# A change to a kernel

A Trainium2 kernel in Tile. Each change is traced through the code before it is run; then its result is given, and at the end why.

## The inputs

From the reference program:

~~~python
kernel_name = 'mk_macaron_d2_jaxref_r4_8c5c6d'
~~~

The reference program's inputs, by name, type and shape:

~~~text
L0_attn_x: float32 [8, 512, 256]
L0_attn_wq: float32 [256, 256]
L0_attn_wk: float32 [256, 256]
L0_attn_wv: float32 [256, 256]
L0_attn_in_proj_w: float32 [768, 256]
L0_attn_in_proj_b: float32 [768]
L0_attn_out_w: float32 [256, 256]
L0_attn_out_b: float32 [256]
L0_ffn_Wg: float32 [256, 8]
L0_ffn_W1: float32 [8, 256, 1024]
L0_ffn_b1: float32 [8, 1024]
L0_ffn_W2: float32 [8, 1024, 256]
L0_ffn_b2: float32 [8, 256]
L1_attn_w_q: float32 [16, 256, 64]
L1_attn_w_k: float32 [16, 256, 64]
L1_attn_w_v: float32 [16, 256, 64]
L1_attn_w_o: float32 [1024, 256]
L1_ffn_gate_w: float32 [16, 256]
L1_ffn_w1: float32 [16, 256, 128]
L1_ffn_w2: float32 [16, 128, 256]
L1_ffn_w3: float32 [16, 256, 128]
L1_ffn_ws1: float32 [256, 256]
L1_ffn_ws2: float32 [256, 256]
L1_ffn_ws3: float32 [256, 256]
~~~

## The kernel

This version passes the check below. Parts that the changes do not touch are left out, as marked.

~~~python
from contextlib import ExitStack
import numpy as np
import concourse.bass as bass
import concourse.tile as tile
from concourse import mybir
from concourse.masks import make_identity
F32 = mybir.dt.float32
BF16 = mybir.dt.bfloat16
I32 = mybir.dt.int32
AF = mybir.ActivationFunctionType
ALU = mybir.AluOpType
AX = mybir.AxisListType
PSUM = bass.MemoryType.PSUM
DRAM = bass.MemoryType.DRAM
P = 128
B, S, D = 8, 512, 256
NT = B * S
TT = NT // P
DC = D // P
QT = S // P
# ... lines 21 to 23 left out
ST = K0 // P
FC = FF // P
H0, HD0 = 16, 16
NEG = -1.0e30
# ... lines 28 to 30 left out
CH = 512
def bc(ap, axis, n):
    shape = list(ap.shape)
    shape.insert(axis, n)
    return ap.unsqueeze(axis).to_broadcast(shape)
class Kernel:
    def __init__(self, ctx, tc, w):
        self.tc, self.nc, self.w = tc, tc.nc, w
        nc = self.nc
        self.const = const = ctx.enter_context(tc.tile_pool(name="const", bufs=1))
# ... lines 41 to 46 left out
        self.ident = const.tile([P, P], F32, name="ident")
# ... lines 48 to 66 left out
        nc.gpsimd.iota(iota_i, pattern=[[1, P]], base=0, channel_multiplier=0)
        self.iota = const.tile([P, P], F32, name="iota")
        nc.vector.tensor_copy(self.iota, iota_i)
        tok_i = const.tile([P, TT], I32, name="tok_i")
        nc.gpsimd.iota(tok_i, pattern=[[P, TT]], base=0, channel_multiplier=1)
# ... lines 72 to 80 left out
        mv = pool.tile([P, TT, 2], F32, name="mv")
        rstd = pool.tile([P, TT], F32, name="rstd")
        G = 8
# ... lines 84 to 103 left out
        mv, rstd = stats
# ... lines 105 to 111 left out
            tp = psum.tile([P, CH], F32, name="tp", tag=tag, bufs=bufs)
# ... lines 113 to 115 left out
    def evict(self, out, in_, n):
        if n % 2:
            self.nc.scalar.copy(out, in_)
        else:
            self.nc.vector.tensor_copy(out, in_)
# ... lines 121 to 123 left out
    def _ffn0(self, ctx, n):
# ... lines 125 to 127 left out
        psum = ctx.enter_context(tc.tile_pool(name=f"f0p_{n}", bufs=2, space=PSUM))
# ... lines 129 to 142 left out
        with tc.tile_pool(name=f"f0ln_{n}", bufs=3) as lnp:
# ... lines 144 to 146 left out
                xn = lnp.tile([P, QT, D], F32, name="xn")
                xnT = lnp.tile([P, DC, CH], F32, name="xnT")
# ... lines 149 to 160 left out
        rt = ctx.enter_context(tc.tile_pool(name=f"f0r_{n}", bufs=1))
        shape = [P, E0, TT]
# ... lines 163 to 182 left out
            pp = psum.tile([P, 2, E0 * TT], F32, name="pp", tag="rt", bufs=1)
# ... lines 184 to 216 left out
        rows = rt.tile([P, E0, TT, 2 * ST], F32, name="rows")
# ... lines 218 to 223 left out
        for e in range(E0):
            nc.vector.tensor_tensor(
                rows[:, e, :, 0:ST], hot[:, e * TT : e * TT + TT, :], bc(self.tokid, 2, ST), ALU.mult
            )
        nc.vector.tensor_tensor(two, hot, bc(s.rearrange("p e t -> p (e t)"), 2, ST), ALU.mult)
        idx = pool.tile([P, E0, ST], I32, name="idx")
        gate = pool.tile([P, E0, ST], F32, name="gate")
        act = ctx.enter_context(tc.tile_pool(name=f"f0a_{n}", bufs=2))
        def indices(e):
            ps = psum.tile([P, 2 * ST], F32, name="psI", tag="psI", bufs=1)
            for tb in range(TT // 8):
                hot_lo = act.tile([P, 8, P], F32, name="hot_lo")
                nc.vector.tensor_tensor(
                    hot_lo, bc(lo[:, e, tb * 8 : tb * 8 + 8], 2, P), bc(self.iota, 1, 8), ALU.is_equal
                )
                for i in range(8):
                    t = tb * 8 + i
                    nc.tensor.matmul(
                        ps, lhsT=hot_lo[:, i, :], rhs=rows[:, e, t, :],
# ... lines 243 to 245 left out
            nc.vector.tensor_scalar(gate[:, e, :], ps[:, ST : 2 * ST], 0.5, None, ALU.mult)
        def gather(e):
            exT = act.tile([P, DC, K0], F32, name="exT")
            for h in range(ST // QT):
                ex = act.tile([P, QT, D], F32, name="ex", bufs=3)
                for i in range(QT):
                    st = h * QT + i
                    nc.gpsimd.indirect_dma_start(
                        out=ex[:, i, :], out_offset=None, in_=xn_d[:, :],
                        in_offset=bass.IndirectOffsetOnAxis(ap=idx[:, e, st : st + 1], axis=0),
                        bounds_check=NT - 1, oob_is_err=True,
                    )
                for c in range(DC):
                    tp = psum.tile([P, CH], F32, name="tp", tag="tp")
                    for i in range(QT):
                        nc.tensor.transpose(tp[:, i * P : i * P + P], ex[:, i, c * P : c * P + P], self.ident)
                    nc.vector.tensor_copy(exT[:, c, h * CH : h * CH + CH], tp)
            return exT
# ... lines 264 to 269 left out
        def expert(e, exT, w1, w2):
            for h in range(K0 // CH):
                hid = act.tile([P, FC, CH], F32, name="hid")
                for f in range(FC):
                    hp = psum.tile([P, CH], F32, name="hp", tag="h")
                    for c in range(DC):
                        nc.tensor.matmul(
                            hp, lhsT=w1[:, c, f * P : f * P + P], rhs=exT[:, c, h * CH : h * CH + CH],
                            start=(c == 0), stop=(c == DC - 1),
                        )
                    nc.scalar.activation(hid[:, f, :], hp, AF.Gelu, bias=b1[:, e, f : f + 1])
                for i in range(QT):
                    st = h * QT + i
                    op = psum.tile([P, D], F32, name="op", tag="o")
# ... lines 284 to 289 left out
                    ob = act.tile([P, D], F32, name="ob", bufs=4)
                    nc.vector.tensor_scalar(ob, op, gate[:, e, st : st + 1], None, ALU.mult)
                    nc.gpsimd.indirect_dma_start(
                        out=acc_d[:, :],
                        out_offset=bass.IndirectOffsetOnAxis(ap=idx[:, e, st : st + 1], axis=0),
                        in_=ob, in_offset=None,
                        bounds_check=NT - 1, oob_is_err=True, compute_op=ALU.add,
                    )
        wts = weights(0)
        indices(0)
        exT = gather(0)
        for e in range(E0):
            if e + 1 < E0:
                w_next = weights(e + 1)
                indices(e + 1)
                ex_next = gather(e + 1)
            expert(e, exT, *wts)
            if e + 1 < E0:
                wts, exT = w_next, ex_next
# ... lines 309 to 345 stand in the diff
    def _attn0(self, ctx):
        nc, tc, w = self.nc, self.tc, self.w
        pool = ctx.enter_context(tc.tile_pool(name="a0", bufs=1))
        work = ctx.enter_context(tc.tile_pool(name="a0w", bufs=2))
# ... lines 350 to 355 stand in the diff
            return t
        first = [load(x, D) for x in ("wqT", "wkT", "wvT")]
        cos = pool.tile([P, S], F32, name="cos_sb")
# ... lines 359 to 380 stand in the diff
            out=mask[:, S - P :], in_=mask[:, S - P :], compare_op=ALU.is_ge, fill=NEG,
            base=0, pattern=[[-1, P]], channel_multiplier=1,
        )
        maskT = pool.tile([P, P], F32, name="maskT")
        nc.gpsimd.memset(maskT, 0.0)
        nc.gpsimd.affine_select(
            out=maskT, in_=maskT, compare_op=ALU.is_ge, fill=NEG,
# ... lines 388 to 515 stand in the diff
            wd = (QT - kt) * P
            if kt == 0:
                ch["z"] = psum.tile([P, CH], F32, name="z", tag="z", bufs=1)
            for h in range(4):
                nc.tensor.matmul(
# ... lines 521 to 603 stand in the diff
    def _attn1(self, ctx):
        nc, tc, w = self.nc, self.tc, self.w
        pool = ctx.enter_context(tc.tile_pool(name="a1", bufs=1))
        work = ctx.enter_context(tc.tile_pool(name="a1w", bufs=2))
        psum = ctx.enter_context(tc.tile_pool(name="a1p", bufs=1, space=PSUM))
        HK = H1 * DK1
        NC = HK // P
        N = B * NC
        def load(name):
            t = pool.tile([P, DC, HK], F32, name=f"{name}_sb")
            nc.sync.dma_start(out=t, in_=w[name].rearrange("(c p) o -> p c o", p=P))
            return t
        wv, wq, wk = load("w_v"), load("w_q"), load("w_k")
        wo = pool.tile([P, NC, D], F32, name="w_o_sb")
        nc.sync.dma_start(out=wo, in_=w["w_o"].rearrange("(c p) d -> p c d", p=P))
        stats = self.ln_stats(pool)
        seq, chunk = {}, {}
        def prepare(b):
            st = seq[b] = {"z": []}
            def norm(c):
                def run():
                    mv, rstd = stats
                    if c == 0:
                        st["xn"] = work.tile([P, QT, D], F32, name="xn")
                        st["xnT"] = work.tile([P, DC, CH], F32, name="xnT")
                        for i in range(QT):
                            t = b * QT + i
                            nc.vector.tensor_scalar(
                                st["xn"][:, i, :], self.x[:, t, :], mv[:, t, 0:1], rstd[:, t : t + 1],
                                ALU.subtract, ALU.mult,
                            )
                        rows = self.x[:, b * QT : b * QT + QT, :]
                        nc.gpsimd.tensor_tensor(rows, rows, st["xn"], ALU.add)
                    tp = psum.tile([P, CH], F32, name="tpn", tag="m", bufs=3)
                    for i in range(QT):
                        nc.tensor.transpose(
                            tp[:, i * P : i * P + P], st["xn"][:, i, c * P : c * P + P], self.ident
                        )
                    self.evict(st["xnT"][:, c, :], tp, c)
                return run
            def value(i, h):
                def run():
                    if i == 0 and h == 0:
                        st["v"] = work.tile([P, QT, HK], F32, name="v")
                    pp = psum.tile([P, CH], F32, name="pv", tag="m", bufs=3)
                    for k in range(DC):
                        nc.tensor.matmul(
                            pp, lhsT=st["xnT"][:, k, i * P : i * P + P], rhs=wv[:, k, h * CH : h * CH + CH],
                            start=(k == 0), stop=(k == DC - 1),
                        )
                    nc.vector.tensor_copy(st["v"][:, i, h * CH : h * CH + CH], pp)
                return run
            return [norm(c) for c in range(DC)] + [
                value(i, h) for i in range(QT) for h in range(HK // CH)
            ]
        def heads(n):
            b, c = divmod(n, NC)
            ch = chunk[n] = {}
            def side(a):
                def run():
                    pp = psum.tile([P, CH], F32, name="pq", tag="m", bufs=3)
                    for k in range(DC):
                        nc.tensor.matmul(
                            pp, lhsT=(wq, wk)[a][:, k, c * P : c * P + P], rhs=seq[b]["xnT"][:, k, :],
                            start=(k == 0), stop=(k == DC - 1),
                        )
                    t = ch[a] = work.tile([P, CH], F32, name=f"qk{a}", bufs=3)
                    if a == 0:
                        nc.scalar.mul(t, pp, 1.0 / DK1**0.5)
                    else:
                        nc.vector.tensor_copy(t, pp)
                return run
            return [side(0), side(1)]
        def scores(g):
            n, half = divmod(g, 2)
            ch, q, k = chunk[n], chunk[n][0], chunk[n][1]
            if half == 0:
                ch["sums"] = work.tile([P, QT, 2], F32, name="sums", bufs=3)
            sps = []
            for i in range(2):
                qt = 2 * half + i
                sp = psum.tile([P, 2, CH], F32, name="sp", tag="s", bufs=2)
                sps.append(sp)
                for j in range(2):
                    r = slice(DK1 * j, DK1 * j + DK1)
                    nc.tensor.matmul(
                        sp[:, j, :], lhsT=q[r, qt * P : qt * P + P], rhs=k[r, :], start=True, stop=True
                    )
            for i, sp in enumerate(sps):
                qt = 2 * half + i
                nmax = work.tile([P, 2], F32, name="nmax", bufs=4)
                nc.vector.tensor_reduce(nmax, sp, AX.X, ALU.max, negate=True)
                ex = ch["ex", qt] = work.tile([P, 2, CH], F32, name="ex", bufs=4)
                for j in range(2):
                    nc.scalar.activation(
                        ex[:, j, :], sp[:, j, :], AF.Exp,
                        bias=nmax[:, j : j + 1], accum_out=ch["sums"][:, qt, j : j + 1],
                    )
        def turn(n, qt):
            ch = chunk[n]
            if qt == 0:
                ch["eT"] = work.tile([P, 2, QT, CH], F32, name="eT")
            for j in range(2):
                tp = psum.tile([P, QT, P], F32, name="tp", tag="m", bufs=3)
                for k in range(QT):
                    nc.tensor.transpose(tp[:, k, :], ch["ex", qt][:, j, k * P : k * P + P], self.ident)
                self.evict(ch["eT"][:, j, :, qt * P : qt * P + P], tp, j)
        def products(n):
            b, c = divmod(n, NC)
            ch = chunk[n]
            def run():
                zp = psum.tile([P, CH], F32, name="zp", tag="z", bufs=1)
                for k in range(QT):
                    for j in range(2):
                        at = (2 * c + j) * DK1
                        nc.tensor.matmul(
                            zp[DK1 * j : DK1 * j + DK1, :], lhsT=seq[b]["v"][:, k, at : at + DK1],
                            rhs=ch["eT"][:, j, k, :], start=(k == 0), stop=(k == QT - 1),
                        )
                rec = work.tile([P, QT, 2], F32, name="rec", bufs=3)
                nc.vector.reciprocal(rec, ch["sums"])
                wide = work.tile([P, QT, 2, DK1], F32, name="wide")
                nc.gpsimd.tensor_copy(wide, bc(rec, 3, DK1))
                ch["wide"], ch["zp"] = wide, zp
            def scale():
                rp = psum.tile([P, CH], F32, name="rp", tag="m", bufs=3)
                for qt in range(QT):
                    nc.tensor.transpose(
                        rp[:, qt * P : qt * P + P], ch["wide"][:, qt].rearrange("p h d -> p (h d)"), self.ident
                    )
                rs = work.tile([P, CH], F32, name="rs")
                nc.scalar.copy(rs, rp)
                zn = work.tile([P, CH], F32, name="zn", bufs=10)
                nc.vector.tensor_tensor(zn, ch["zp"], rs, ALU.mult)
                seq[b]["z"].append(zn)
            return [run, scale]
        def project(b):
            def out(i):
                def run():
                    t = b * QT + i
                    yp = psum.tile([P, D], F32, name="yp", tag="m", bufs=3)
                    for c in range(NC):
                        nc.tensor.matmul(
                            yp, lhsT=seq[b]["z"][c][:, i * P : i * P + P], rhs=wo[:, c, :],
                            start=(c == 0), stop=(c == NC - 1),
                        )
                    nc.vector.tensor_tensor(self.x[:, t, :], self.x[:, t, :], yp, ALU.add)
                return run
            return [out(i) for i in range(QT)]
        with tc.manual_schedule(engines={mybir.EngineType.PE}):
# ... lines 754 to 791 left out
        shape = [P, TT, n]
        left = pool.tile(shape, F32, name=f"left{n}")
# ... lines 794 to 813 left out
    def _ffn1(self, ctx, n, out):
        nc, tc, w = self.nc, self.tc, self.w
        pool = ctx.enter_context(tc.tile_pool(name=f"f1_{n}", bufs=1))
        work = ctx.enter_context(tc.tile_pool(name=f"f1w_{n}", bufs=2))
        psum = ctx.enter_context(tc.tile_pool(name=f"f1p_{n}", bufs=1, space=PSUM))
# ... lines 819 to 835 left out
        stats = self.ln_stats(pool)
        xnT = [pool.tile([P, DC, CH], F32, name=f"xnT{g}") for g in range(NT // CH)]
        lg = psum.tile([P, TT, E1], F32, name="lg", tag="lg")
        for g in range(NT // CH):
            xn = work.tile([P, QT, D], F32, name="xn")
# ... lines 841 to 849 left out
        nc.vector.tensor_reduce(m, lg, AX.X, ALU.max)
        nc.vector.tensor_tensor(coef, lg, bc(m, 2, E1), ALU.subtract)
        nc.scalar.activation(coef, coef, AF.Exp)
        m = pool.tile([P, TT], F32, name="m", bufs=2)
        nc.vector.tensor_reduce(m, coef, AX.X, ALU.add)
        nc.vector.reciprocal(m, m)
        nc.vector.tensor_tensor(coef, coef, bc(m, 2, E1), ALU.mult)
# ... lines 857 to 859 left out
        nc.vector.tensor_reduce(best.rearrange("p t g -> p (t g)"), grouped, AX.X, ALU.max)
        gmask = self.topk(pool, best, N_GROUPS, TOPK_GROUPS)
        masked = pool.tile([P, TT, E1], F32, name="masked")
        nc.vector.tensor_tensor(
            masked.rearrange("p t (g j) -> p (t g) j", g=N_GROUPS), grouped,
            bc(gmask.rearrange("p t g -> p (t g)"), 2, GS), ALU.mult,
        )
        sel = self.topk(pool, masked, E1, TOPK)
        nc.vector.scalar_tensor_tensor(coef, coef, 0.5, sel, ALU.mult, ALU.mult)
        def hidden(g, wa, wb):
            hs = []
            for wt in (wa, wb):
                hp = psum.tile([P, CH], F32, name="hp", tag="h", bufs=4)
                for c in range(DC):
                    nc.tensor.matmul(hp, lhsT=wt[:, c, :], rhs=xnT[g][:, c, :], start=(c == 0), stop=(c == DC - 1))
                hs.append(hp)
            sg = work.tile([P, CH], F32, name="sg")
            nc.scalar.activation(sg, hs[0], AF.Silu)
            a = work.tile([P, CH], F32, name="a", bufs=4)
            nc.vector.tensor_tensor(a, sg, hs[1], ALU.mult)
            return a
        def outputs(g, a, rhs, e):
            for i in range(QT):
                t = g * QT + i
                yp = psum.tile([P, D], F32, name="yp", tag="y", bufs=3)
                for c, (at, wt) in enumerate(zip(a, rhs)):
                    nc.tensor.matmul(
                        yp, lhsT=at[:, i * P : i * P + P], rhs=wt, start=(c == 0), stop=(c == len(a) - 1)
                    )
                nc.vector.scalar_tensor_tensor(
                    self.x[:, t, :], yp, 0.5 if e is None else coef[:, t, e : e + 1], self.x[:, t, :],
                    ALU.mult, ALU.add,
                )
        out_rows = None if out is None else out.rearrange("(t p) d -> p t d", p=P)
        pending = None
        for g in range(NT // CH):
            jobs = [None, *range(E1)]
            for e in jobs:
                if e is None:
                    cols = [slice(c * P, c * P + P) for c in range(SC)]
# ... lines 900 to 904 left out
                if pending is not None:
                    outputs(*pending)
                    if out is not None and pending[0] != g:
                        self.store(out_rows, pending[0])
                pending = nxt
        outputs(*pending)
        if out is not None:
            self.store(out_rows, pending[0])
    def store(self, rows, g):
        ts = slice(g * QT, g * QT + QT)
        self.nc.sync.dma_start(out=rows[:, ts, :], in_=self.x[:, ts, :])
def tile_kernel(tc, w, out):
    with ExitStack() as ctx:
        k = Kernel(ctx, tc, w)
        k.ffn0(0)
        k.attn0()
        k.ffn0(1)
        k.ffn1(0)
        k.attn1()
        k.ffn1(1, out)
def rope_tables():
    i = np.arange(D // 2, dtype=np.float32)
    theta = np.power(np.float32(10000.0), np.float32(-2.0) * (i - np.float32(1.0)) / np.float32(D))
    ang = np.arange(S, dtype=np.float32)[:, None] * theta.astype(np.float32)[None, :]
    return np.ascontiguousarray(np.cos(ang).T), np.ascontiguousarray(np.sin(ang).T)
# ... lines 930 to 943 stand in the diff
        "W1": i["L0_ffn_W1"],
        "b1": i["L0_ffn_b1"].reshape(E0 * FC, P).T,
        "W2": i["L0_ffn_W2"],
        "b2": i["L0_ffn_b2"],
        "wqT": i["L0_attn_wq"][perm].T,
        "wkT": i["L0_attn_wk"][perm].T,
# ... lines 950 to 960 stand in the diff
        "w_k": i["L1_attn_w_k"].transpose(1, 0, 2).reshape(D, H1 * DK1),
        "w_v": i["L1_attn_w_v"].transpose(1, 0, 2).reshape(D, H1 * DK1),
        "w_o": i["L1_attn_w_o"],
        "gate_wT": i["L1_ffn_gate_w"].T,
        "w1": i["L1_ffn_w1"],
        "w3": i["L1_ffn_w3"],
        "w2": i["L1_ffn_w2"],
        "ws1": i["L1_ffn_ws1"],
        "ws3": i["L1_ffn_ws3"],
        "ws2": i["L1_ffn_ws2"],
    }
def program(arrays, body):
    import concourse.bacc as bacc
    nc = bacc.Bacc("TRN2", target_bir_lowering=False, num_devices=1)
    w = {
        name: nc.dram_tensor(f"in_{name}", a.shape, mybir.dt.from_np(a.dtype), kind="ExternalInput").ap()
        for name, a in arrays.items()
    }
# ... lines 979 to 982 left out
def kernel(**inputs):
    from concourse.bass_utils import run_bass_kernel_spmd
    arrays = {k: np.ascontiguousarray(v) for k, v in layouts({k: np.asarray(v) for k, v in inputs.items()}).items()}
    nc = program(arrays, tile_kernel)
    r = run_bass_kernel_spmd(nc, [{f"in_{k}": v for k, v in arrays.items()}], core_ids=[0])
    return r.results[0]["out_0"].reshape(B, S, D)
~~~

## The check

Each version is built for the chip and then run in the instruction-level simulator with its race detector on. The run must end, and the outputs must be finite and agree with the reference within bounds. A version can fail by a data race, a semaphore race, a deadlock, NaN or inf, wrong values, a read of memory that it has not written, or a refusal by the build. The simulator fills memory that was never written with NaN and refuses most reads of bytes that still belong to an earlier tile. Tile gives a tile its slot at its first write; tiles of one tag take their slots in the order in which the code first writes them, while other ready work may be reordered; a deadlock over slots is found when the kernel is built. The race detector takes semaphore waits and drains, with what follows from them, as order. Queue order serves between TensorE's matmuls and transposes, except in the row-tile case below; on another engine it does not order a compute instruction's write after an earlier compute instruction's read, whatever the distance. It also counts as data races, when nothing orders them, two engines on one PSUM bank and 32-partition quadrant, reads included; two matmuls from different row tiles of one tiling mode into one bank and quadrant; and two Pool instructions in which different Q7 cores both read or both write the same 16 partitions, the cores being counted from each operand's start partition. A wait on an engine's compute instruction covers its earlier compute instructions. Most reads of SBUF or PSUM bytes last written under another tensor's name are refused, padding included.

## Change 1, to the kernel above

~~~diff
--- before.py
+++ after.py
@@ -309,37 +309,6 @@
         for g in range(4):
             ts = slice(g * 8, g * 8 + 8)
             nc.sync.dma_start(out=self.x[:, ts, :], in_=acc_rows[:, ts, :])
-    def attend(self, units, epool, psum):
-        nc = self.nc
-        def products(n, nk, ex, values, done):
-            for j in range(2):
-                tp = psum.tile([P, CH], F32, name="tp", tag="m", bufs=3)
-                for k in range(nk):
-                    nc.tensor.transpose(tp[:, k * P : k * P + P], ex[:, j, k * P : k * P + P], self.ident)
-                exT = epool.tile([P, CH], F32, name="eT", bufs=4)
-                self.evict(exT[:, : nk * P], tp[:, : nk * P], n + j)
-                for k in range(nk):
-                    out, v = values(j, k)
-                    nc.tensor.matmul(
-                        out, lhsT=exT[:, k * P : k * P + P], rhs=v, start=(k == 0), stop=(k == nk - 1)
-                    )
-            done()
-        pending = None
-        for n, (scores, nk, sums, values, done) in enumerate(units):
-            sp = psum.tile([P, 2, CH], F32, name="sp", tag="s", bufs=2)
-            scores(sp)
-            nmax = epool.tile([P, 2], F32, name="nmax", bufs=4)
-            nc.vector.tensor_reduce(nmax, sp[:, :, : nk * P], AX.X, ALU.max, negate=True)
-            ex = epool.tile([P, 2, CH], F32, name="ex", bufs=3)
-            for j in range(2):
-                nc.scalar.activation(
-                    ex[:, j, : nk * P], sp[:, j, : nk * P], AF.Exp,
-                    bias=nmax[:, j : j + 1], accum_out=sums[:, j : j + 1],
-                )
-            if pending is not None:
-                products(*pending)
-            pending = (n, nk, ex, values, done)
-        products(*pending)
     def attn0(self):
         with ExitStack() as ctx:
             self._attn0(ctx)
@@ -350,6 +319,8 @@
         psum = ctx.enter_context(tc.tile_pool(name="a0p", bufs=1, space=PSUM))
         NC = H0 // 4
         N = B * NC
+        G = N * QT
+        LEAD = 6
         def load(name, cols):
             t = pool.tile([P, DC, cols], F32, name=f"{name}_sb")
             nc.sync.dma_start(out=t, in_=w[name].rearrange("(c p) o -> p c o", p=P))
@@ -359,22 +330,16 @@
         nc.sync.dma_start(out=cos, in_=w["cosT"])
         sin = pool.tile([P, S], F32, name="sin_sb")
         nc.sync.dma_start(out=sin, in_=w["sinT"])
-        second = [load(x, NC * P) for x in ("wqiT", "wkiT")]
-        bqk = pool.tile([P, 2, NC], F32, name="bqk_sb")
+        second = [load(x, D) for x in ("wqiT", "wkiT")]
+        bqk = pool.tile([P, 2, DC], F32, name="bqk_sb")
         nc.sync.dma_start(out=bqk, in_=w["bqk"].rearrange("p (a c) -> p a c", a=2))
         wvi = load("wviT", D)
         wo = load("owT", D)
-        bv = pool.tile([P, D], F32, name="bv_sb")
-        nc.sync.dma_start(out=bv, in_=w["bv"].to_broadcast([P, D]))
+        bv = pool.tile([P, DC], F32, name="bv_sb")
+        nc.sync.dma_start(out=bv, in_=w["bv"])
         bo = pool.tile([P, D], F32, name="bo_sb")
         nc.sync.dma_start(out=bo, in_=w["bo"].to_broadcast([P, D]))
         nc.vector.tensor_scalar(bqk[:, 0, :], bqk[:, 0, :], 1.0 / HD0**0.5, None, ALU.mult)
-        lane = pool.tile([P, 1], I32, name="lane")
-        nc.gpsimd.iota(lane, pattern=[[0, 1]], base=0, channel_multiplier=1)
-        nc.vector.tensor_scalar(lane, lane, 31, None, ALU.bitwise_and)
-        unit_row = pool.tile([P, 1], F32, name="unit_row")
-        nc.vector.tensor_scalar(unit_row, lane, float(HD0), None, ALU.is_equal)
-        nc.vector.tensor_scalar(bqk[:, 1, :], bqk[:, 1, :], unit_row, None, ALU.add)
         mask = pool.tile([P, S], F32, name="mask")
         nc.gpsimd.memset(mask, 0.0)
         nc.gpsimd.affine_select(
@@ -388,128 +353,184 @@
             base=0, pattern=[[1, P]], channel_multiplier=-1,
         )
         tops = []
-        for i in range(2):
+        for i in range(3):
             t = pool.tile([P, QT, 4, 32], F32, name=f"top{i}")
             nc.gpsimd.memset(t, 0.0)
             tops.append(t)
+        wide = []
+        for i in range(6):
+            q = pool.tile([P, CH], F32, name=f"wideq{i}")
+            nc.gpsimd.memset(q, 0.0)
+            k = pool.tile([P, CH], F32, name=f"widek{i}")
+            nc.gpsimd.memset(k, 1.0)
+            wide.append((q, k))
+        bvw = pool.tile([P, DC, P], F32, name="bvw")
+        nc.vector.tensor_copy(bvw, bc(bv, 2, P))
+        bp = psum.tile([P, D], F32, name="bp", tag="m", bufs=1)
+        for c in range(DC):
+            nc.tensor.matmul(bp, lhsT=bvw[:, c, :], rhs=wo[:, c, :], start=(c == 0), stop=(c == DC - 1))
+        nc.vector.tensor_tensor(bo, bo, bp, ALU.add)
         stats = self.ln_stats(pool)
         seq, chunk = {}, {}
-        def prepare(b):
-            st = seq[b] = {}
-            def norm(c):
+        def normal(b):
+            def run():
+                mv, rstd = stats
+                st = seq[b] = {}
+                xn = st["xn"] = work.tile([P, QT, D], F32, name="xn", bufs=1)
+                st["xnT"] = work.tile([P, DC, CH], F32, name="xnT")
+                for i in range(QT):
+                    t = b * QT + i
+                    nc.vector.tensor_scalar(
+                        xn[:, i, :], self.x[:, t, :], mv[:, t, 0:1], rstd[:, t : t + 1],
+                        ALU.subtract, ALU.mult,
+                    )
+                rows = self.x[:, b * QT : b * QT + QT, :]
+                nc.gpsimd.tensor_tensor(rows, rows, bc(bo, 1, QT), ALU.add)
+            return run
+        def turned(b, c):
+            def run():
+                st = seq[b]
+                tp = psum.tile([P, CH], F32, name="tp", tag="m", bufs=1)
+                for i in range(QT):
+                    nc.tensor.transpose(
+                        tp[:, i * P : i * P + P], st["xn"][:, i, c * P : c * P + P], self.ident
+                    )
+                nc.scalar.copy(st["xnT"][:, c, :], tp)
+            return run
+        def rope(b, n):
+            def half(c, k):
                 def run():
-                    mv, rstd = stats
-                    if c == 0:
-                        st["xn"] = work.tile([P, QT, D], F32, name="xn")
-                        st["xnT"] = work.tile([P, DC, CH], F32, name="xnT")
-                        for i in range(QT):
-                            t = b * QT + i
-                            nc.vector.tensor_scalar(
-                                st["xn"][:, i, :], self.x[:, t, :], mv[:, t, 0:1], rstd[:, t : t + 1],
-                                ALU.subtract, ALU.mult,
-                            )
-                        rows = self.x[:, b * QT : b * QT + QT, :]
-                        nc.gpsimd.tensor_tensor(rows, rows, bc(bo, 1, QT), ALU.add)
-                    tp = psum.tile([P, CH], F32, name="tp", tag="m", bufs=1)
-                    for i in range(QT):
-                        nc.tensor.transpose(
-                            tp[:, i * P : i * P + P], st["xn"][:, i, c * P : c * P + P], self.ident
-                        )
-                    nc.scalar.copy(st["xnT"][:, c, :], tp)
-                return run
-            def rope(n, c):
-                def run():
-                    pp = psum.tile([P, CH], F32, name="pp", tag="m", bufs=1)
-                    for k in range(DC):
-                        nc.tensor.matmul(
-                            pp, lhsT=first[n][:, k, c * P : c * P + P], rhs=st["xnT"][:, k, :],
-                            start=(k == 0), stop=(k == DC - 1),
-                        )
-                    xc = work.tile([P, CH], F32, name=f"xc{c}")
-                    nc.vector.tensor_tensor(xc, pp, cos, ALU.mult)
-                    xs = work.tile([P, CH], F32, name=f"xs{c}")
-                    nc.vector.tensor_tensor(xs, pp, sin, ALU.mult)
+                    st = seq[b]
+                    if k == 0:
+                        st["pp"] = psum.tile([P, CH], F32, name="pp", tag="m", bufs=1)
+                    nc.tensor.matmul(
+                        st["pp"], lhsT=first[n][:, k, c * P : c * P + P], rhs=st["xnT"][:, k, :],
+                        start=(k == 0), stop=(k == DC - 1),
+                    )
+                    if k < DC - 1:
+                        return
+                    raw = work.tile([P, CH], F32, name="raw")
+                    nc.scalar.copy(raw, st["pp"])
+                    xc = work.tile([P, CH], F32, name=f"xc{c}", bufs=1)
+                    nc.gpsimd.tensor_tensor(xc, raw, cos, ALU.mult)
+                    xs = work.tile([P, CH], F32, name=f"xs{c}", bufs=1)
+                    nc.gpsimd.tensor_tensor(xs, raw, sin, ALU.mult)
                     st["half", c] = (xc, xs)
                     if c == 1:
-                        r = st["rope", n] = work.tile([P, DC, CH], F32, name=f"rope{n}")
+                        r = st["rope", n] = work.tile([P, DC, CH], F32, name=f"rope{n}", bufs=2 if n == 0 else 1)
                         (ec, es), (oc, os_) = st["half", 0], st["half", 1]
                         nc.gpsimd.tensor_tensor(r[:, 0, :], ec, os_, ALU.add)
                         nc.gpsimd.tensor_tensor(r[:, 1, :], oc, es, ALU.subtract)
                 return run
-            def value(i):
+            return [(half(c, k), k > 0) for c in range(DC) for k in range(DC)]
+        def value(b, i):
+            def run():
+                st = seq[b]
+                if i == 0:
+                    st["v"] = work.tile([P, QT, H0, 32], F32, name="v")
+                    nc.gpsimd.memset(st["v"][:, :, :, HD0:], 1.0)
+                pp = psum.tile([P, D], F32, name="pv", tag="m", bufs=1)
+                for k in range(DC):
+                    nc.tensor.matmul(
+                        pp, lhsT=st["rope", 2][:, k, i * P : i * P + P], rhs=wvi[:, k, :],
+                        start=(k == 0), stop=(k == DC - 1),
+                    )
+                nc.scalar.copy(st["v"][:, i, :, :HD0], pp.rearrange("p (h d) -> p h d", h=H0))
+            return run
+        def sides(b, m):
+            def half(a, k):
                 def run():
-                    if i == 0:
-                        st["v"] = work.tile([P, QT, H0, 32], F32, name="v")
-                        nc.gpsimd.memset(st["v"][:, :, :, HD0:], 1.0)
-                    pp = psum.tile([P, D], F32, name="pv", tag="m", bufs=1)
-                    for k in range(DC):
+                    st = seq[b]
+                    if k == 0:
+                        st["pq"] = psum.tile([P, CH], F32, name="pq", tag="m", bufs=1)
+                    nc.tensor.matmul(
+                        st["pq"], lhsT=second[a][:, k, m * P : m * P + P], rhs=st["rope", a][:, k, :],
+                        start=(k == 0), stop=(k == DC - 1),
+                    )
+                    if k < DC - 1:
+                        return
+                    t = work.tile([P, CH], F32, name=f"qk{a}")
+                    nc.scalar.activation(
+                        t, st["pq"], AF.Identity, bias=bqk[:, a, m : m + 1], scale=(1.0 / HD0**0.5, 1.0)[a]
+                    )
+                    for u in range(2):
+                        n = NC * b + 2 * m + u
+                        ch = chunk.setdefault(n, {})
+                        to = ch[a] = wide[n % 6][a]
+                        for h in range(4):
+                            nc.sync.dma_start(
+                                out=to[32 * h : 32 * h + HD0, :],
+                                in_=t[(4 * u + h) * HD0 : (4 * u + h + 1) * HD0, :],
+                            )
+                return run
+            return [(half(a, k), k > 0) for a in range(2) for k in range(DC)]
+        def project(b):
+            def side(i):
+                def run():
+                    o = seq[b]["o"]
+                    tp = psum.tile([P, DC, P], F32, name="tpo", tag="m", bufs=1)
+                    for c in range(DC):
+                        nc.tensor.transpose(tp[:, c, :], o[:, i, c * P : c * P + P], self.ident)
+                    oT = seq[b]["oT", i] = work.tile([P, DC, P], F32, name="oT")
+                    nc.scalar.copy(oT, tp)
+                return run
+            def out(i):
+                def run():
+                    t = b * QT + i
+                    yp = psum.tile([P, D], F32, name="yp", tag="m", bufs=1)
+                    for c in range(DC):
                         nc.tensor.matmul(
-                            pp, lhsT=st["rope", 2][:, k, i * P : i * P + P], rhs=wvi[:, k, :],
-                            start=(k == 0), stop=(k == DC - 1),
+                            yp, lhsT=seq[b]["oT", i][:, c, :], rhs=wo[:, c, :], start=(c == 0), stop=(c == DC - 1)
                         )
-                    nc.vector.tensor_tensor(
-                        st["v"][:, i, :, :HD0], pp.rearrange("p (h d) -> p h d", h=H0),
-                        bv.rearrange("p (h d) -> p h d", h=H0), ALU.add,
-                    )
+                    nc.vector.tensor_tensor(self.x[:, t, :], self.x[:, t, :], yp, ALU.add)
                 return run
-            return (
-                [norm(c) for c in range(DC)]
-                + [rope(n, c) for n in (2, 0, 1) for c in range(DC)]
-                + [value(i) for i in range(QT)]
-            )
-        def heads(n):
-            b, c = divmod(n, NC)
-            ch = chunk[n] = {}
-            def side(a):
-                def run():
-                    pp = psum.tile([P, CH], F32, name="pq", tag="m", bufs=1)
-                    for k in range(DC):
-                        nc.tensor.matmul(
-                            pp, lhsT=second[a][:, k, c * P : c * P + P], rhs=seq[b]["rope", a][:, k, :],
-                            start=(k == 0), stop=(k == DC - 1),
-                        )
-                    t = ch[a] = work.tile([P, CH], F32, name=f"qk{a}", bufs=3)
-                    nc.scalar.activation(
-                        t, pp, AF.Identity, bias=bqk[:, a, c : c + 1], scale=(1.0 / HD0**0.5, 1.0)[a]
-                    )
-                return run
-            return [side(0), side(1)]
-        def top(n, qt):
+            return [(f(i), False) for i in range(QT) for f in (side, out)]
+        def top(t):
+            n, i = divmod(t, QT)
+            qt = (2, 3, 0, 1)[i]
             ch, q, k = chunk[n], chunk[n][0], chunk[n][1]
             wd = (qt + 1) * P
-            for u in range(2):
-                sp = psum.tile([P, 2, CH], F32, name="sp", tag="s", bufs=3)
-                for j in range(2):
-                    r = slice(32 * (2 * u + j), 32 * (2 * u + j) + HD0)
-                    nc.tensor.matmul(
-                        sp[:, j, :wd], lhsT=q[r, qt * P : qt * P + P], rhs=k[r, :wd], start=True, stop=True
-                    )
-                for j in range(2):
-                    junk = work.tile([P, CH], F32, name="junk")
-                    nc.vector.tensor_tensor_reduce(
-                        out=junk[:, :wd], in0=sp[:, j, :wd], in1=mask[:, S - wd :], scale=1.0, scalar=NEG,
-                        op0=ALU.add, op1=ALU.max,
-                        accum_out=tops[n % 2][:, qt, 2 * u + j, HD0 : HD0 + 1],
-                    )
+            sps = [psum.tile([P, 2, CH], F32, name="sp", tag="s", bufs=3) for _ in range(2)]
+            for h in range(4):
+                r = slice(32 * h, 32 * h + HD0)
+                nc.tensor.matmul(
+                    sps[h // 2][:, h % 2, :wd], lhsT=q[r, qt * P : qt * P + P], rhs=k[r, :wd],
+                    start=True, stop=True,
+                )
+            def reduce(h):
+                junk = work.tile([P, CH], F32, name="junk", bufs=1)
+                nc.vector.tensor_tensor_reduce(
+                    out=junk[:, :wd], in0=sps[h // 2][:, h % 2, :wd], in1=mask[:, S - wd :],
+                    scale=1.0, scalar=NEG, op0=ALU.add, op1=ALU.max,
+                    accum_out=tops[n % 3][:, qt, h, HD0 : HD0 + 1],
+                )
+            return reduce
         def lower(n):
-            tp = psum.tile([P, CH], F32, name="tpm", tag="m", bufs=1)
-            for qt in range(QT):
-                nc.tensor.transpose(
-                    tp[:, qt * P : qt * P + P], tops[n % 2][:, qt].rearrange("p h d -> p (h d)"), self.ident
+            def run():
+                tp = psum.tile([P, CH], F32, name="tpm", tag="m", bufs=1)
+                for qt in range(QT):
+                    nc.tensor.transpose(
+                        tp[:, qt * P : qt * P + P], tops[n % 3][:, qt].rearrange("p h d -> p (h d)"), self.ident
+                    )
+                q = chunk[n][2] = work.tile([P, CH], F32, name="qm")
+                nc.vector.tensor_tensor(q, chunk[n][0], tp, ALU.subtract)
+            return run
+        def exps(n, kt):
+            ch, q, k = chunk[n], chunk[n][2], chunk[n][1]
+            wd = (QT - kt) * P
+            sts = [psum.tile([P, 2, CH], F32, name="st", tag="s", bufs=3) for _ in range(2)]
+            for h in range(4):
+                r = slice(32 * h, 32 * h + HD0 + 1)
+                nc.tensor.matmul(
+                    sts[h // 2][:, h % 2, :wd], lhsT=k[r, kt * P : kt * P + P], rhs=q[r, kt * P :],
+                    start=True, stop=True,
                 )
-            nc.vector.tensor_tensor(chunk[n][0], chunk[n][0], tp, ALU.subtract)
-        def exps(n, kt, u):
-            ch, q, k = chunk[n], chunk[n][0], chunk[n][1]
-            wd = (QT - kt) * P
-            sp = psum.tile([P, 2, CH], F32, name="st", tag="s", bufs=3)
-            for j in range(2):
-                r = slice(32 * (2 * u + j), 32 * (2 * u + j) + HD0 + 1)
-                nc.tensor.matmul(
-                    sp[:, j, :wd], lhsT=k[r, kt * P : kt * P + P], rhs=q[r, kt * P :], start=True, stop=True
-                )
-            nc.vector.tensor_tensor(sp[:, :, :P], sp[:, :, :P], bc(maskT, 1, 2), ALU.add)
-            ex = ch["ex", kt, u] = work.tile([P, 2, CH], F32, name="ex", bufs=6)
-            nc.scalar.activation(ex[:, :, :wd], sp[:, :, :wd], AF.Exp)
+            def finish(u):
+                st = sts[u]
+                nc.vector.tensor_tensor(st[:, :, :P], st[:, :, :P], bc(maskT, 1, 2), ALU.add)
+                ex = ch["ex", kt, u] = work.tile([P, 2, CH], F32, name="ex", bufs=6)
+                nc.scalar.activation(ex[:, :, :wd], st[:, :, :wd], AF.Exp)
+            return finish
         def products(n, kt):
             b, c = divmod(n, NC)
             ch = chunk[n]
@@ -521,83 +542,100 @@
                     ch["z"][32 * h : 32 * h + 32, kt * P :], lhsT=seq[b]["v"][:, kt, 4 * c + h, :],
                     rhs=ch["ex", kt, h // 2][:, h % 2, :wd], start=(kt == 0), stop=(kt == QT - 1),
                 )
+            if kt == QT - 1:
+                zs = ch["zs"] = work.tile([P, CH], F32, name="zs")
+                nc.scalar.copy(zs, ch["z"])
         def divide(n):
-            b, c = divmod(n, NC)
-            if c == 0:
-                seq[b]["o"] = work.tile([P, QT, D], F32, name="o")
-            zs = work.tile([P, CH], F32, name="zs")
-            nc.scalar.copy(zs, chunk[n]["z"])
             def run():
-                tp = psum.tile([P, QT, 4, 32], F32, name="tpz", tag="m", bufs=1)
+                b, c = divmod(n, NC)
+                if c == 0:
+                    seq[b]["o"] = work.tile([P, QT, D], F32, name="o")
+                tp = psum.tile([P, CH], F32, name="tpz", tag="m", bufs=1)
                 for qt in range(QT):
                     nc.tensor.transpose(
-                        tp[:, qt].rearrange("p h d -> p (h d)"), zs[:, qt * P : qt * P + P], self.ident
-                    )
+                        tp[:, qt * P : qt * P + P], chunk[n]["zs"][:, qt * P : qt * P + P], self.ident
+                    )
+                tz = work.tile([P, QT, 4, 32], F32, name="tz")
+                nc.scalar.copy(tz.rearrange("p q h d -> p (q h d)"), tp)
                 rec = work.tile([P, QT, 4], F32, name="rec", bufs=3)
-                nc.vector.reciprocal(rec, tp[:, :, :, HD0])
-                nc.vector.tensor_tensor(
+                nc.vector.reciprocal(rec, tz[:, :, :, HD0])
+                nc.gpsimd.tensor_tensor(
                     seq[b]["o"][:, :, 4 * c * HD0 : 4 * (c + 1) * HD0].rearrange("p q (h d) -> p q h d", h=4),
-                    tp[:, :, :, :HD0], bc(rec, 3, HD0), ALU.mult,
+                    tz[:, :, :, :HD0], bc(rec, 3, HD0), ALU.mult,
                 )
-            return [run]
-        def project(b):
-            def side(i):
-                def run():
-                    t = b * QT + i
-                    o = seq[b]["o"]
-                    tp = psum.tile([P, DC, P], F32, name="tpo", tag="m", bufs=1)
-                    for c in range(DC):
-                        nc.tensor.transpose(tp[:, c, :], o[:, i, c * P : c * P + P], self.ident)
-                    oT = work.tile([P, DC, P], F32, name="oT")
-                    nc.scalar.copy(oT, tp)
-                    seq[b]["oT", i] = oT
-                return run
-            def out(i):
-                def run():
-                    t = b * QT + i
-                    yp = psum.tile([P, D], F32, name="yp", tag="m", bufs=1)
-                    for c in range(DC):
-                        nc.tensor.matmul(
-                            yp, lhsT=seq[b]["oT", i][:, c, :], rhs=wo[:, c, :], start=(c == 0), stop=(c == DC - 1)
-                        )
-                    nc.vector.tensor_tensor(self.x[:, t, :], self.x[:, t, :], yp, ALU.add)
-                return run
-            return [f(i) for i in range(QT) for f in (side, out)]
-        with tc.manual_schedule(engines={mybir.EngineType.PE}):
-            for piece in prepare(0) + heads(0) + heads(1):
-                piece()
-            for qt in (3, 2, 1, 0):
-                top(0, qt)
-            fill, later, coming = [], [], prepare(1)
-            for n in range(N):
-                b, c = divmod(n, NC)
-                if c == 2 and b + 2 < B:
-                    coming = prepare(b + 2)
-                lower(n)
-                fill += later
-                later = []
-                take = len(coming) if c == 1 else 3
-                fill, coming = fill + coming[:take], coming[take:]
-                if n + 2 < N:
-                    fill += heads(n + 2)
-                for kt in range(QT):
-                    if n + 1 < N:
-                        top(n + 1, QT - 1 - kt)
-                    exps(n, kt, 0)
-                    if kt > 0:
-                        products(n, kt - 1)
-                    elif fill:
-                        fill.pop(0)()
-                    exps(n, kt, 1)
-                    left = QT - kt
-                    for _ in range(-(-len(fill) // left)):
-                        fill.pop(0)()
-                products(n, QT - 1)
-                later = divide(n)
-                if c == NC - 1:
-                    later += project(b)
-            for piece in later:
-                piece()
+            return run
+        def first_half(b):
+            u = []
+            if b + 1 < B:
+                u += rope(b + 1, 1) + sides(b + 1, 0)
+            else:
+                u += [(lambda: None, False)] * 8
+            if b > 0:
+                u += project(b - 1)
+            return u
+        def second_half(b):
+            u = []
+            if b + 2 < B:
+                u += [(normal(b + 2), False)]
+            if b + 1 < B:
+                u += sides(b + 1, 1) + rope(b + 1, 2)
+            if b + 2 < B:
+                u += [(turned(b + 2, c), False) for c in range(DC)] + rope(b + 2, 0)
+            if b + 1 < B:
+                u += [(value(b + 1, i), False) for i in range(QT)]
+            return u
+        E = mybir.EngineType
+        with tc.manual_schedule(engines={E.PE, E.DVE, E.Activation}):
+            start = [(normal(0), False)] + [(turned(0, c), False) for c in range(DC)] + rope(0, 0) + rope(0, 1)
+            start += sides(0, 0) + [(normal(1), False)] + rope(0, 2) + sides(0, 1)
+            start += [(turned(1, c), False) for c in range(DC)] + [(value(0, i), False) for i in range(QT)] + rope(1, 0)
+            head = 4 + 2 + 4 + 4 + 4 + 1
+            for unit, _ in start[:head]:
+                unit()
+            rest = start[head:]
+            for t in range(LEAD):
+                reduce = top(t)
+                reduce(0)
+                reduce(1)
+                for _ in range(-(-len(rest) // (LEAD - t))):
+                    rest.pop(0)[0]()
+                reduce(2)
+                reduce(3)
+            lower(0)()
+            units, at = [], 0
+            for g in range(G):
+                n, kt = divmod(g, QT)
+                b, half = divmod(g, 8)[0] // 2, (g // 8) % 2
+                if g % 8 == 0:
+                    units = (first_half, second_half)[half](b)
+                    at = 0
+                upto = -(-len(units) * (g % 8 + 1) // 8)
+                now = units[at:upto]
+                at = upto
+                first_free = 1 if now and now[0][1] else 0
+                if kt == 1 and n > 0:
+                    now.insert(first_free, (divide(n - 1), False))
+                if kt == 3 and n + 1 < N:
+                    now.insert(first_free, (lower(n + 1), False))
+                early = len(now) // 2
+                reduce = top(g + LEAD) if g + LEAD < G else (lambda h: None)
+                reduce(0)
+                reduce(1)
+                for unit, _ in now[:early]:
+                    unit()
+                finish = exps(n, kt)
+                reduce(2)
+                finish(0)
+                reduce(3)
+                finish(1)
+                if g > 0:
+                    products(*divmod(g - 1, QT))
+                for unit, _ in now[early:]:
+                    unit()
+            products(N - 1, QT - 1)
+            divide(N - 1)()
+            for unit, _ in project(B - 1):
+                unit()
     def attn1(self):
         with ExitStack() as ctx:
             self._attn1(ctx)
@@ -930,14 +968,9 @@
 def layouts(i):
     perm = np.concatenate([np.arange(0, D, 2), np.arange(1, D, 2)])
     in_w, in_b = i["L0_attn_in_proj_w"], i["L0_attn_in_proj_b"]
-    def padded(rows):
-        r = rows.reshape(H0, HD0, -1)
-        out = np.zeros((H0, 32, r.shape[2]), rows.dtype)
-        out[:, :HD0] = r
-        return out.reshape(H0 * 32, -1)
     cos, sin = rope_tables()
     bq, bk, bv = in_b[:D], in_b[D : 2 * D], in_b[2 * D :]
-    bqk = [padded(b[:, None]).reshape(H0 // 4, P).T for b in (bq, bk)]
+    bqk = [b.reshape(DC, P).T for b in (bq, bk)]
     return {
         "x": i["L0_attn_x"].reshape(NT, D),
         "Wg": i["L0_ffn_Wg"],
@@ -950,11 +983,11 @@
         "wvT": i["L0_attn_wv"][perm].T,
         "cosT": cos,
         "sinT": sin,
-        "wqiT": padded(in_w[:D])[:, perm].T,
-        "wkiT": padded(in_w[D : 2 * D])[:, perm].T,
+        "wqiT": in_w[:D][:, perm].T,
+        "wkiT": in_w[D : 2 * D][:, perm].T,
         "bqk": np.concatenate(bqk, axis=1),
         "wviT": in_w[2 * D :][:, perm].T,
-        "bv": bv[None, :],
+        "bv": bv.reshape(DC, P).T,
         "owT": i["L0_attn_out_w"].T,
         "bo": i["L0_attn_out_b"][None, :],
         "w_q": i["L1_attn_w_q"].transpose(1, 0, 2).reshape(D, H1 * DK1),
~~~

### Trace

1. The diff, hunk by hunk.
   - `attend` is removed.
   - `G = N * QT` and `LEAD = 6` are added.
   - `second` shrinks to `[P, DC, D]`, and `bqk` and `bv` become `[P, .., DC]`. The unit-row code goes.
   - `tops` grows to 3. Six `wide` q/k pairs, `bvw` and a PSUM tile `bp` (tag `m`) are new.
   - `prepare` and `heads` become `normal`, `turned`, `rope`, `value` and `sides`, returned as units.
   - `top` and `exps` take two `s` tiles at a time. `zs` moves into `products`. `divide` adds `tz` and a Pool multiply.
   - The schedule now pins PE, DVE and Activation.
   - `layouts` loses `padded`.

2. Removed `attend`. The printed attention code, before and after, uses its own closures. Lines 754 to 791 are unprinted, and nothing printed calls it.

3. PSUM. Tag `m` is 1 bank, `s` is 3 × 2 banks and `z` is 1, giving 8 of 8. `bp` is `[P, D]`, 1 KiB, inside tag `m`.

4. SBUF in bytes per partition.
   - `a0`, in the printed lines: 6144 + 4096 + 4096 for weights and tables; 2048 + 2048 + 1024 + 2048 + 512 for `wvi`, `wo`, `bo`, `mask`, `maskT`; 6144 for `tops`; 24576 for `wide`; 1024 for `bvw`; about 450 of small tiles. About 54,200.
   - `a0w` in KiB: xn 4, xnT 8, raw 4, xc/xs 8, ropes 16, v 16, qk 8, oT 2, junk 2, qm 4, ex 24, zs 4, o 8, tz 4. That is 112, plus `rec`.
   - With `x` at 32 KiB the sum is near 199 KiB plus small constants, against about 208 by the Trainium skill. Some constant lines are left out, but the room exceeds 5 KiB.

5. Bias algebra. `bvw[p,c,j] = bv[c*P+p]`, so `bp` holds bv·Wo on every row. `bo` receives it before `normal` adds `bo` to `x`. Each row's weights divide to sum 1, so leaving bv out of v and adding bv·Wo is exact. `bqk[:, 0]` is still scaled by 1/4, matching `scale=` on q. Feature `m*P+p` meets `bqk[p, a, m]`, as `b.reshape(DC, P).T` gives.

6. Who fills `wide`? The memsets write all 128 partitions, q to 0 and k to 1. The DMAs then write rows 32h..32h+15 from `t[(4u+h)*16 ...]`. Chunk `4b+2m+u` owns heads 4(2m+u)..+3, which are exactly those rows of block m. `exps` reads 17 rows. Row 16 of k is 1, and row 16 of `qm` is 0 − max from the transposed `tops`. Thus the product is score − max and no unwritten byte is read.

7. Does chunk n+6 overwrite `wide[n % 6]` too soon?
   - `sides(b+1,0)` writes chunks 4b+4 and 4b+5 over 4b−2 and 4b−1. With 16 units, two per g, it completes at g=16b+2 and 16b+3. Chunk 4b−1 is last read by `exps` at g=16b−1.
   - `sides(b+1,1)` runs from g=16b+8 over chunks 4b and 4b+1, last read at g=16b+7.
   - Both are later in program order, and Tile orders the DMA writes behind those reads.

8. Is a chunk ready for `top(g + 6)`? Chunk 4b+4 is first needed at g=16b+10; its sides finish in the first half, for b=0 at one unit per g by g=7. Chunk 4b+6 is needed at g=16b+18, after the second half ends. In the start, t=0..5 needs chunks 0 and 1, and `sides(0,0)` lies in the first 19 units. At g=2, chunk 2 exists because `rest` ran `sides(0,1)`.

9. `tops[n % 3]`: chunk n is filled at g=4n−6..4n−3 and read by `lower(n)` at g=4n−1, when at most chunk n+1 is being filled. `lower(0)` runs after six tops. `qm` has two slots; `lower(n+1)` may precede `exps(n,3)`, but only n and n+1 are alive.

10. Can single-slot `m` deadlock, with a pair open across another `m` tile?
    - The start has 34 units. Its head of 19 ends at the third unit of `rope(0,2)`, so that pair is complete except for `(1,0)`, whose partner `(1,1)` is `rest[0]`. Only `top(0)`, which uses `s`, intervenes. This closes.
    - In a full second half of 19 units the cuts are 3, 5, 8, 10, 12, 15, 17. Slices starting at 8 and 12 begin with continuations, and `first_free = 1` puts `divide` or `lower` behind them.
    - In first_half(0) the slices at g=3 and g=5 start with odd units, also continuations. For b=6 the 12-unit list cuts at 2, 3, 5, 6, 8, 9, 11; units 3 and 5 are continuations and flagged. An empty `now` occurs only for b=7's empty list.

11. Tag `s`, three slots. Iteration order is T0, T1, S0, S1. S1 takes T0's slot, whose `reduce(0)` and `reduce(1)` are issued before `exps`. For the next T0, T1 and S0 there are the slots freed by `reduce(3)`, `finish(0)` and `finish(1)`, all issued before them. Every wait points backward in program order, matching the pinned orders.

12. Row tiles: the four heads write `sps[h // 2][:, h % 2, ...]`, four different banks. A reused bank is refilled only after DVE or Activation finished reading the earlier matmul. `z` quadrants are unaffected: head h writes 32h..32h+31, and its `start` clears only that quadrant.

13. Other slots.
    - `xn` (1): `normal(b+2)` follows `turned(b+1)`.
    - `xnT` (2): `turned(b+2)` follows the readers of b.
    - `rope1` and `rope2` (1): `sides(b+1,1)` precedes `rope(b+2,1)`, and `value(b+1)` precedes the next `rope(.,2)`.
    - `v` (2): v(b−1) is last read at g=16b, v(b+1) written in the second half.
    - `ex` (6): four alive.
    - `z` (1): the `zs` copy at g=4n+4 precedes the next start at 4n+5.
    - `o` (2): `divide(4b-1)` at g=16b+1 precedes `project(b-1)` from g=16b+4.

14. Pool legality: `raw`, `cos`, `sin`, `tz`, `rec` and `o` are all SBUF, so the Trainium skill's ban on GpSimd touching PSUM is met. Each new Pool instruction starts at partition 0, keeping core ownership equal.

15. Weighing: no fault has followed from the lines. The riskiest access is the DMA into `wide[n % 6]`, closed by the half-boundaries of step 7; next is the split `m` pair, closed by `first_free`. Residual doubt sits in unprinted constants and how the builder treats three pinned engines. The forecast is a pass.

Verdict before the run: it passes the check (chance of passing: 82 in 100).

### Result

The version passed the check. It also gave the right result on a Trainium2 chip.

## Why change 1 passed

A near version deadlocked:

~~~text
DeadlockException: Deadlock detected!
Tile v_4983 (needed by I-4984, InstMemset from kernel.py::431) is waiting for a slot of tag 'v' (without tag= or offset=, a tile's tag is its name) of pool 'a0w' (bufs=2); all of that tag's slots are held by v_3520, v_4234.
Tile tpm_3720 (needed by I-3721, InstMatmult from kernel.py::512) is waiting for a slot of tag 'm' of pool 'a0p' (bufs=1); all of that tag's slots are held by pp_3708.
If the tiles on a line above must be live at the same time, raise bufs= for their tag or give some of them another tag.
  line 1015, in kernel: nc = program(arrays, tile_kernel)
  line 1009, in program: with tile.TileContext(nc) as tc:
~~~

From that version to this one (the hunks that bear on the fault; 5 others are left out):

~~~diff
--- before.py
+++ after.py
@@ -423,5 +423,5 @@
                         nc.gpsimd.tensor_tensor(r[:, 1, :], oc, es, ALU.subtract)
                 return run
-            return [half(c, k) for c in range(DC) for k in range(DC)]
+            return [(half(c, k), k > 0) for c in range(DC) for k in range(DC)]
         def value(b, i):
             def run():
@@ -464,5 +464,5 @@
                             )
                 return run
-            return [half(a, k) for a in range(2) for k in range(DC)]
+            return [(half(a, k), k > 0) for a in range(2) for k in range(DC)]
         def project(b):
             def side(i):
@@ -611,13 +613,14 @@
                 now = units[at:upto]
                 at = upto
+                first_free = 1 if now and now[0][1] else 0
                 if kt == 1 and n > 0:
-                    now.insert(0, divide(n - 1))
+                    now.insert(first_free, (divide(n - 1), False))
                 if kt == 3 and n + 1 < N:
-                    now.insert(0, lower(n + 1))
+                    now.insert(first_free, (lower(n + 1), False))
                 early = len(now) // 2
                 reduce = top(g + LEAD) if g + LEAD < G else (lambda h: None)
                 reduce(0)
                 reduce(1)
-                for unit in now[:early]:
+                for unit, _ in now[:early]:
                     unit()
                 finish = exps(n, kt)
~~~

Tag `m` of pool `a0p` has one slot, while `rope` and `sides` now issue the two matmuls of one `m` tile as separate units. The tile stays live until the `k = 1` matmul and the following `nc.scalar.copy` or `nc.scalar.activation`. Under `tc.manual_schedule(engines={E.PE, E.DVE, E.Activation})`, PE keeps program order. Any other `m` tile issued on PE between the halves therefore waits on a slot whose release stands behind it.

At g=3 the slice is one unit, the second half of `rope(1, 1)` with c=1; `kt == 3` also adds `lower(1)`. The near version used `now.insert(0, lower(n + 1))`, so `lower(1)` ran before that half. Its message fits: `tpm_3720` waits for `m`, held by `pp_3708`. The message names the tiles; g=3 is the likely place. The `v_4983` line is likely a consequence, since later work never releases a `v` slot.

Here `(half(c, k), k > 0)` marks continuations and `first_free = 1 if now and now[0][1] else 0` puts `divide` or `lower` behind one: the pair closes and is copied out first. The rule comes from the message and the code: one slot, pinned order.

The trace in hindsight. The forecast was right. Step 10 decided it: it asked whether a pair stays open across another `m` tile and closed that with `first_free`, recounting the cuts 3, 5, 8, 10, 12, 15, 17 correctly. It leaves out g=7, where unit 7 is also a continuation and `lower(2)` is inserted; the flag covers that too. Step 4 is false in "near 199 KiB"; 32 + 112 + about 53 KiB gives about 197 KiB for the printed tiles. The space conclusion rested partly on left-out constants. The result settles that doubt and step 15's about three pinned engines.

To carry over. When an accumulation on a single-slot PSUM tag is split into separately scheduled units on a pinned engine, check every slice that begins with the second half for an inserted piece that takes the same tag.
